# A change to a kernel

A Trainium2 kernel in raw Bass. Each change is traced through the code before it is run; then its result is given, and at the end why.

## The inputs

The reference program's inputs, by name, type and shape:

~~~text
x: float32 [2, 256, 128]
ctx_1024: float32 [2, 512, 128]
g_xattn: float32 [1]
g_ffn: float32 [1]
L0_xattn_Wq1: float32 [128, 512]
L0_xattn_Wk1: float32 [128, 512]
L0_xattn_Wv1: float32 [128, 512]
L0_xattn_Wk2: float32 [128, 512]
L0_xattn_Wv2: float32 [128, 512]
L0_xattn_Wo: float32 [512, 128]
L0_xattn_bo: float32 [128]
L0_ffn_gate_w: float32 [128, 8]
L0_ffn_gate_b: float32 [8]
L0_ffn_w1: float32 [8, 128, 512]
L0_ffn_b1: float32 [8, 512]
L0_ffn_w2: float32 [8, 512, 128]
L0_ffn_b2: float32 [8, 128]
L0_ffn_ws1: float32 [128, 512]
L0_ffn_bs1: float32 [512]
L0_ffn_ws2: float32 [512, 128]
L0_ffn_bs2: float32 [128]
~~~

## The kernel

This version passes the check below. Parts that the changes do not touch are left out, as marked.

~~~python
from contextlib import ExitStack
from math import log
import concourse.bass as bass
from concourse import mybir
F32 = mybir.dt.float32
F16 = mybir.dt.float16
ALU = mybir.AluOpType
ACT = mybir.ActivationFunctionType
AX_X = mybir.AxisListType.X
P = 128
B = 2
T1 = 256
T2 = 512
D = 128
HEADS = 8
DH = 64
INNER = HEADS * DH
PAIRS = HEADS // 2
KEYS = T1 + T2
KT = KEYS // P
QT = T1 // P
NT = B * QT
NH = B * HEADS
E = 8
NE = E + 1
HID = 512
HC = HID // P
NW = 6
WK2, WK1, WQ, WV2, WV1, WO = range(NW)
RING = 7
EORDER = [E] + list(range(E))
EPS = 1e-5
S_ACTV = 64.0
S_W = 1024.0
S_SCORE = S_ACTV * S_ACTV
SHIFT_ROW = S_SCORE
P_SCALE = S_ACTV
SHIFT_P = log(P_SCALE) * DH ** 0.5
NONE = -3.0e38
PICKED = 3.0e38
KT2 = 2
UPP = KT // KT2
NPAIR = B * PAIRS
NU = NPAIR * UPP
RINGP = 7
RINGE = 3
CHUNK0 = -(UPP + 1)
DOUBLE0 = 15
FFN0 = NU
NF = B * NE
STEPS = FFN0 + NF + 4
BIAS_STEP = 13
EARLY = 5
EARLY_HI_STEP = (4, 6, 8, 10)
EARLY_LO_STEP = (6, 8, 10, 12)
W1_STEP = {5: FFN0, 6: FFN0 + 1, 7: FFN0 + 4, 8: FFN0 + 5}
W2_STEP = {2: FFN0 + 2, 3: FFN0 + 3, 4: FFN0 + 6, 5: FFN0 + 7, 6: FFN0 + 8, 7: FFN0 + 9, 8: FFN0 + 10}
W1_LATE, W2_LATE = list(W1_STEP), list(W2_STEP)
TAIL_O0, TAIL_O1, TAIL_WO, TAIL_X, TAIL_GATE, TAIL_COMB, TAIL_B2 = TAIL_STAGES = range(7)
TAIL_STEP = [dict(zip(TAIL_STAGES, (16, 17, 19, 22, 23, 28, 29))),
             dict(zip(TAIL_STAGES, (27, 27, 28, 31, 32, 36, 37)))]
COMB_STEP = [26, 35]
IN_BANK6 = [(TAIL_O1, 1), (TAIL_COMB, 0), (TAIL_B2, 0)]
def tail_of(s):
    return [(b, t) for b in range(B) for t in TAIL_STAGES if TAIL_STEP[b][t] == s]
def chunk_of(s):
    p, c = divmod(s - CHUNK0, UPP)
    return (p, c) if 0 <= p < NPAIR else None
def shift_of(s):
    p, r = divmod(s + 1, UPP)
    return p if r == 0 and 0 <= p < NPAIR else None
def values_of(s):
    if s >= NU + 1:
        return NH - 2 + s - (NU + 1) if s <= NU + 2 else None
    p, r = divmod(s - (UPP + 2), UPP)
    return 2 * p + r if p >= 0 and r < 2 and p < NPAIR - 1 else None
PRE = [(("tc", 0), 0), (("tx", 0), 2), (("k", 0, 0), 4), (("q0", 0), 7), (("tx", 1), 6)]
LATE = {
# ... lines 79 to 95 left out
PLACED = PRE + [it for s in sorted(LATE) for it in LATE[s]]
ITEMS = [it for it, _ in PLACED]
BANK = [bank for _, bank in PLACED]
NI = len(ITEMS)
WARM_START, WARM_LAYERNORM, WARM_STEP = 14, 9, 12
HI_BY_DVE = [("q0", 0)]
LO_BY_POOL = [("k", 0, 0), ("v", 0, 0), ("k", 0, 1)]
RAW_SLOT = {("k", 0, 0): 2, ("v", 0, 0): 1, ("k", 0, 1): 2}
EVICTED = [it for it in ITEMS if it not in HI_BY_DVE]
LO_BY_DVE = [it for it in ITEMS if it[0] in ("k", "q", "q0", "v") and it not in LO_BY_POOL]
def late_items(s):
    n = len(PRE) + sum(len(LATE[r]) for r in LATE if r < s)
    return list(range(n, n + len(LATE.get(s, []))))
def items_at(s):
    if s >= 0:
        return late_items(s - 1)
    return [n for r in range(CHUNK0, 0) for n in late_items(r)] if s == -1 else []
def banks_of(n):
    return {BANK[n], BANK[n] + 1} if ITEMS[n][0] == "k" else {BANK[n]}
def last_in(n, bank):
    return max([m for m in range(n) if bank in banks_of(m)], default=None)
def score_buf(u):
    return 0 if u < DOUBLE0 else (u - DOUBLE0 + 1) % 2
def score_before(u):
    return max([v + 1 for v in range(u) if score_buf(v) == score_buf(u)], default=0)
LO_LAST = NU - 1
HB = 3
NHID = 3
FULL32 = [*range(NE), NF - 1]
SPLIT_HID = [k for k in range(NF) if k not in FULL32]
def hid_splits(k):
    return sum(1 for m in SPLIT_HID if m <= k)
def plan_misc():
    uses = []
    for s in range(STEPS):
        if s == BIAS_STEP:
            uses.append(("b1", 0))
        for b, t in tail_of(s):
            uses.append((t, b))
    return {u: n for n, u in enumerate(uses)}
MISC = plan_misc()
def same_bank_before(use):
    return max([n + 1 for u, n in MISC.items() if n < MISC[use] and (u in IN_BANK6) == (use in IN_BANK6)], default=0)
def block_kernel(nc, x, ctx_in, g_xattn, g_ffn, Wq1, Wk1, Wv1, Wk2, Wv2, Wo, bo,
                 gate_w, gate_b, w1, b1, w2, b2, ws1, bs1, ws2, bs2, out):
    stack = ExitStack()
    with stack:
        def sb(name, shape, dt):
            return stack.enter_context(nc.sbuf_tensor(name, shape, dt))
        def sem(name):
            return stack.enter_context(nc.semaphore(name))
# ... lines 147 to 150 left out
        ring = sb("ring", [P, RING, 2, 512], F32)
        wa = sb("wa", [P, NW, 512], F32)
        wf = sb("wf", [P, 2, NE, 2, 512], F16)
# ... lines 154 to 159 left out
        ctx_sb = [wf[:, b, E - 1, :, :].rearrange("p a n -> p (a n)").bitcast(F32).rearrange("p (t d) -> p t d", d=D)
                  for b in range(B)]
        qo = sb("qo", [P, 2, NT, INNER], F16)
        q_nat = qo[:, :, :, :].rearrange("p a (b t) n -> p a b (t n)", b=B).rearrange(
            "p a b (h n) -> p a b h n", h=PAIRS)
        oT = kflat.bitcast(F32)[:, 0:NT * INNER].rearrange("p (t n) -> p t n", t=NT)
        pick_q = sb("pick_q", [P, QT, P], F32)
        ones_row = sb("ones_row", [P, P], F16)
        shift = sb("shift", [P, 2, T1], F16)
        part = sb("part", [P, 2, 2, 2, QT], F32)
        nmax = sb("nmax", [P, 2, P], F32)
        v_hi = sb("v_hi", [P, B * KT, HEADS, DH + 1], F16)
        v_lo = sb("v_lo", [P, B * KT, HEADS, DH], F16)
        p_hi = sb("p_hi", [P, RINGP, 2, KT2 * T1], F16)
        p_lo = sb("p_lo", [P, RINGP, 2, KT2 * T1], F16)
        o_sb = sb("o_sb", [P, NT, INNER], F32)
        xn = sb("xn", [P, NT, D], F32)
        acc = sb("acc", [P, NT, D], F32)
        x2T = sb("x2T", [P, NT * P], F32)
        x2h = sb("x2h", [P, 2, NT * P], F16)
        zeros = sb("zeros", [P, 256], F16)
        ident = sb("ident", [P, P], F32)
        b1_rows = sb("b1_rows", [NE * HC, P], F32)
        b1T = sb("b1T", [P, NE * HC], F32)
        b2_rows = sb("b2_rows", [NE, D], F32)
        gw = sb("gw", [P, E], F32)
        gb = sb("gb", [P, E], F32)
        bo_sb = sb("bo_sb", [P, D], F32)
        gates = sb("gates", [P, 4], F32)
        scales = sb("scales", [P, 2], F32)
        rsum = sb("rsum", [P, NH, QT], F32)
        stats = sb("stats", [P, 2 * NT, 6], F32)
        mv = sb("mv", [P, 2 * NT, 2], F32)
        vare = sb("vare", [P, 2 * NT], F32)
        rstd = sb("rstd", [P, 2 * NT], F32)
        c_mhalf = sb("c_mhalf", [P, 2 * NT], F32)
        c_sw = sb("c_sw", [P, 1], F32)
        c_e = sb("c_e", [P, QT], F32)
        logit = sb("logit", [P, NT, 2 * E], F32)
        top8 = sb("top8", [P, NT, 8], F32)
        pick8 = sb("pick8", [P, NT, 8], F32)
        marked = sb("marked", [P, NT, 2 * E], F32)
        mask = sb("mask", [P, NT, E], F32)
# ... lines 203 to 212 left out
        banks = stack.enter_context(nc.psum_tensor("banks", [P, 8, 512], F32))
        def span(first, n):
            return banks[:, first:first + 2, :].rearrange("p a n -> p (a n)")[:, 0:n]
        def max_bank(p, c):
            return 2 if (p, c) == (0, 1) else 0
        def units(u):
            first = 2 + 2 * score_buf(u)
            return banks[:, first:first + 2, :]
# ... lines 221 to 223 left out
        def tail_bank(b, s):
            return banks[:, 6, :] if (s, b) in IN_BANK6 else misc
# ... lines 226 to 229 left out
        ld_f = [sem(f"ld_f{j}") for j in range(NE)]
# ... lines 231 to 247 left out
        shift_done = sem("shift_done")
        score_ps = sem("score_ps")
        exp_done = sem("exp_done")
        ph_act = sem("ph_act")
        pl_done = sem("pl_done")
        pd_done = sem("pd_done")
        pv_ps = sem("pv_ps")
        o_done = sem("o_done")
        misc_ps = sem("misc_ps")
        misc_hi = sem("misc_hi")
        misc_done = sem("misc_done")
        pick_done, gate_done, gate_sum = sem("pick_done"), sem("gate_done"), sem("gate_sum")
        comb_part, comb_ready = sem("comb_part"), sem("comb_ready")
        scales_done = sem("scales_done")
        e_scaled, e_hi, e_lo = sem("e_scaled"), sem("e_hi"), sem("e_lo")
        ed_lo = sem("ed_lo")
        hh_act = sem("hh_act")
        w1_hi, w1_lo = sem("w1_hi"), sem("w1_lo")
        w2_hi, w2_lo = sem("w2_hi"), sem("w2_lo")
        h_ps = sem("h_ps")
        gelu_done = sem("gelu_done")
        hh_done, hl_done = sem("hh_done"), sem("hl_done")
        y_ps = sem("y_ps")
        y_done = sem("y_done")
        stored = sem("stored")
        x_d = x.rearrange("b (t p) d -> b p t d", p=P)
        ctx_d = ctx_in.rearrange("b (t p) d -> b p t d", p=P)
        out_d = out.rearrange("b (t p) d -> b p t d", p=P)
        w_d = {WK2: Wk2, WK1: Wk1, WQ: Wq1, WV2: Wv2, WV1: Wv1}
        def ring_f(j):
            return ring[:, j % RING]
        def early_part(j):
            return 2 if j < 2 else 1
        def flat(ap):
            return ap.rearrange("p a n -> p (a n)")
        def wait_hi(engine, item):
            if item in HI_BY_DVE:
                engine.wait_ge(q0_hi, HI_BY_DVE.index(item) + 1)
            else:
                engine.wait_ge(item_hi, EVICTED.index(item) + 1)
        def wait_lo(engine, item):
            if item in LO_BY_POOL:
                engine.wait_ge(item_pl, LO_BY_POOL.index(item) + 1)
            else:
                engine.wait_ge(item_lo, LO_BY_DVE.index(item) + 1)
        def wait_read(engine, item):
            if item in LO_BY_POOL:
                engine.wait_ge(item_raw, LO_BY_POOL.index(item) + 1)
            elif item in LO_BY_DVE:
                engine.wait_ge(item_lo, LO_BY_DVE.index(item) + 1)
            else:
                engine.wait_ge(item_hi, EVICTED.index(item) + 1)
        def q_item(b, p):
            return ("q", p) if p > 0 else ("q0", b)
        def ctx_cols(b, t):
            return slice(b * T2 + t * P, b * T2 + (t + 1) * P)
        def item_out(n):
            kind = ITEMS[n][0]
            if kind in ("q0", "tx"):
                return banks[:, BANK[n], 0:T1]
            return span(BANK[n], KEYS) if kind == "k" else banks[:, BANK[n], :]
        def item_halves(item):
            kind = item[0]
            if kind == "k":
                return [k_nat[:, a, item[1], item[2], :] for a in range(2)]
            if kind == "q":
                return [q_nat[:, a, :, item[1], :] for a in range(2)]
            if kind == "q0":
                return [q_nat[:, a, item[1], 0, :] for a in range(2)]
            t = item[1] * KT + item[2]
            return [v_hi[:, t, :, 0:DH], v_lo[:, t, :, :]]
        def item_like(item, ap):
            if item[0] == "q":
                return ap.rearrange("p (b n) -> p b n", b=B)
            if item[0] == "v":
                return ap.rearrange("p (h d) -> p h d", d=DH)
            return ap
        def raw_of(item):
            return prob[:, RAW_SLOT[item], 0:KEYS if item[0] == "k" else INNER]
        block = stack.enter_context(nc.Block())
        @block.sync
        def _(sp):
            def load_a(w):
                if w == WO:
                    sp.dma_start(wa[:, w, :].rearrange("p (c n) -> p c n", n=D),
                                 Wo.rearrange("(c p) n -> p c n", p=P)).then_inc(ld_w[w], 16)
                else:
                    sp.dma_start(wa[:, w, :], w_d[w]).then_inc(ld_w[w], 16)
            def load_f(j):
                e = EORDER[j]
                slot = ring_f(j)
                src1, src2 = (ws1, ws2) if e == E else (w1[e], w2[e])
                if j >= RING:
                    sp.wait_ge(y_ps, j - RING + 1)
                sp.dma_start(slot[:, 0, :], src1).then_inc(ld_f[j], 16)
                sp.dma_start(slot[:, 1, :].rearrange("p (c n) -> p c n", n=D),
                             src2.rearrange("(c p) n -> p c n", p=P)).then_inc(ld_f[j], 16)
            for b in range(B):
                sp.dma_start(x_sb[:, QT * b:QT * b + QT, :], x_d[b]).then_inc(ld_x[b], 16)
# ... lines 347 to 353 left out
            sp.dma_start(gw[:, :], gate_w).then_inc(ld_rows, 16)
            sp.dma_start(b1_rows[0:E * HC, :], b1.rearrange("e (c p) -> (e c) p", p=P)).then_inc(ld_rows, 16)
            sp.dma_start(b1_rows[E * HC:, :], bs1.rearrange("(c p) -> c p", p=P)).then_inc(ld_rows, 16)
            sp.dma_start(b2_rows[0:E, :], b2).then_inc(ld_rows, 16)
            sp.dma_start(b2_rows[E:, :], bs2.rearrange("(a n) -> a n", a=1)).then_inc(ld_rows, 16)
            for j in range(1, NE):
                load_f(j)
            sp.wait_ge(y_done, QT * NE)
            sp.dma_start(out_d[0], acc[:, 0:QT, :]).then_inc(stored, 16)
            for t in range(QT):
                sp.wait_ge(y_done, QT * (NF - 1) + t + 1)
                sp.dma_start(out_d[1][:, t, :], acc[:, QT + t, :]).then_inc(stored, 16)
            sp.wait_ge(stored, 16 * (1 + QT))
        @block.gpsimd
        def _(pool):
            n = 0
            def link(ins):
                nonlocal n
                n += 1
                ins.then_inc(pool_chain, 1)
                pool.wait_ge(pool_chain, n)
            nc.gpsimd.memset(c_mhalf[:, :], -0.5).then_inc(consts, 1)
            link(nc.gpsimd.memset(ident[:, :], 0.0))
            nc.gpsimd.affine_select(out=ident[:, :], in_=ident[:, :], compare_op=ALU.not_equal, fill=1.0,
                                    base=0, pattern=[[-1, P]], channel_multiplier=1).then_inc(consts, 1)
            pool.wait_ge(consts, 2)
            link(nc.gpsimd.memset(pick_q[:, :, :], 0.0))
            for half in range(2):
                link(nc.gpsimd.affine_select(out=pick_q[:, :, :], in_=pick_q[:, :, :], compare_op=ALU.not_equal,
                                             fill=1.0 / SHIFT_ROW, base=-DH * half, pattern=[[-1, QT], [0, P]],
                                             channel_multiplier=1))
            nc.gpsimd.memset(nmax[:, :, :], 0.0).then_inc(consts, 1)
            nc.gpsimd.memset(ones_row[:, :], SHIFT_ROW).then_inc(consts, 1)
            for b in range(B):
                at = slice(QT * b, QT * b + QT)
                pool.wait_ge(var_ready, b + 1)
                nc.gpsimd.tensor_tensor(rstd[:, at], vare[:, at], c_mhalf[:, at], ALU.pow).then_inc(rstd_ready, 1)
            nc.gpsimd.memset(v_hi[:, :, :, DH:DH + 1], S_ACTV).then_inc(consts, 1)
            link(nc.gpsimd.memset(c_sw[:, :], S_W))
            link(nc.gpsimd.memset(c_e[:, :], 2.718281828459045))
            nc.gpsimd.memset(logit[:, :, :], NONE).then_inc(consts, 1)
            nc.gpsimd.memset(pick8[:, :, :], NONE).then_inc(consts, 1)
            nc.gpsimd.memset(comb[:, :, :], 1.0).then_inc(consts, 1)
            def early_hi(j):
                pool.wait_ge(ld_f[j], 32)
                n = early_part(j)
                nc.gpsimd.tensor_tensor(flat(wf[:, 0, EORDER[j], 0:n, :]), flat(ring_f(j)[:, 0:n, :]),
                                        c_sw[:, :].broadcast_to([P, n * 512]), ALU.mult).then_inc(e_hi, 1)
            def early_scaled(j):
                src = ring_f(j).rearrange("p a n -> p (a n)")
                pool.wait_ge(e_hi, j + 1)
                nc.gpsimd.tensor_tensor(src, src, c_sw[:, :].broadcast_to([P, 2 * 512]), ALU.mult).then_inc(e_scaled, 1)
            def early_lo(j):
                pool.wait_ge(e_scaled, j + 1)
                nc.gpsimd.tensor_tensor(wf[:, 1, EORDER[j], :, :].rearrange("p a n -> p (a n)"),
                                        ring_f(j).rearrange("p a n -> p (a n)"),
                                        wf[:, 0, EORDER[j], :, :].rearrange("p a n -> p (a n)"),
                                        ALU.subtract).then_inc(e_lo, 1)
            def item_lo_of(item):
                hi, lo = item_halves(item)
                pool.wait_ge(item_raw, LO_BY_POOL.index(item) + 1)
                nc.gpsimd.tensor_tensor(lo, item_like(item, raw_of(item)), hi, ALU.subtract).then_inc(item_pl, 1)
            def add_bias():
                pool.wait_ge(tanh_done, 1)
                pool.wait_ge(ld_bo, 16)
                link(nc.gpsimd.tensor_scalar(bo_sb[:, :], bo_sb[:, :], gates[:, 2:3], None, ALU.mult))
                pool.wait_ge(xn_ready, NT)
                for t in range(NT):
                    nc.gpsimd.tensor_tensor(x_sb[:, t, :], x_sb[:, t, :], bo_sb[:, :], ALU.add).then_inc(xb_done, 1)
            add_bias()
            item_lo_of(("k", 0, 0))
            item_lo_of(("v", 0, 0))
            early_hi(0)
            item_lo_of(("k", 0, 1))
            early_scaled(0)
            def prob_lo(u):
                pool.wait_ge(ph_act, u + 1)
                nc.gpsimd.tensor_tensor(p_lo[:, u % RINGP, :, :].rearrange("p a n -> p (a n)"), prob[:, u % RINGE, :],
                                        p_hi[:, u % RINGP, :, :].rearrange("p a n -> p (a n)"),
                                        ALU.subtract).then_inc(pl_done, 1)
            for i in range(STEPS):
                if 0 <= i - 1 < LO_LAST:
                    prob_lo(i - 1)
                if i == 1:
                    early_lo(0)
                if i in EARLY_HI_STEP:
                    early_hi(EARLY_HI_STEP.index(i) + 1)
                k = i - FFN0 - 1
                if k in SPLIT_HID:
                    pool.wait_ge(hh_done, hid_splits(k))
                    pool.wait_ge(hh_act, hid_splits(k))
                    nc.gpsimd.tensor_tensor(hid_lo[:, k % HB, :], hid[:, k % NHID, :], hid_hi[:, k % HB, :],
                                            ALU.subtract).then_inc(hl_done, 1)
                for b, s in tail_of(i - 1):
                    if s == TAIL_WO:
                        t = NT + QT * b
                        at = slice(QT * b, QT * b + QT)
                        pool.wait_ge(var_ready, B + b + 1)
                        link(nc.gpsimd.tensor_scalar(vare[:, t:t + QT], mv[:, t:t + QT, 1], EPS, None, ALU.add))
                        link(nc.gpsimd.tensor_tensor(rstd[:, t:t + QT], vare[:, t:t + QT], c_mhalf[:, t:t + QT],
                                                     ALU.pow))
                        link(nc.gpsimd.tensor_scalar(away[:, 0, at], mv[:, t:t + QT, 0], -1.0, None, ALU.mult))
                        nc.gpsimd.tensor_tensor(away[:, 1, at], away[:, 0, at], rstd[:, t:t + QT],
                                                ALU.mult).then_inc(rstd_ready, 1)
                    if s == TAIL_GATE:
                        at = slice(QT * b, QT * b + QT)
                        pool.wait_ge(pick_done, b + 1)
                        link(nc.gpsimd.tensor_tensor(gdiff[:, at], top8[:, at, 1], top8[:, at, 0], ALU.subtract))
                        link(nc.gpsimd.tensor_tensor(gexp[:, at], c_e[:, :], gdiff[:, at], ALU.pow))
# ... lines 463 to 466 left out
                        nc.gpsimd.tensor_tensor(first[:, at, :], first[:, at, :], mask[:, at, :],
                                                ALU.mult).then_inc(gate_done, 1)
        @block.scalar
        def _(act):
            act.dma_start(ctx_sb[0], ctx_d[0]).then_inc(ld_ctx[0], 16)
            act.dma_start(gates[:, 0:1], g_xattn.partition_broadcast(P)).then_inc(ld_small, 16)
            act.dma_start(gates[:, 1:2], g_ffn.partition_broadcast(P)).then_inc(ld_small, 16)
            act.dma_start(bo_sb[:, :], bo.partition_broadcast(P)).then_inc(ld_bo, 16)
            def tanh_gates():
                act.wait_ge(ld_small, 32)
                nc.scalar.activation(gates[:, 2:4], gates[:, 0:2], ACT.Tanh).then_inc(tanh_done, 1)
                act.wait_ge(tanh_done, 1)
                nc.scalar.activation(scales[:, 1:2], gates[:, 3:4], ACT.Copy, scale=1.0 / S_W).then_inc(scales_done, 1)
            def item_of(n):
                item = ITEMS[n]
                act.wait_ge(item_ps, n + 1)
                src = item_out(n)
                if item[0] == "tx":
                    dst, s = xT[:, item[1] * T1:(item[1] + 1) * T1], 1.0
                elif item[0] == "tc":
                    dst, s = cT[:, item[1] * T2:(item[1] + 1) * T2], 1.0
                else:
                    dst, s = item_halves(item)[0], S_ACTV
                    src = item_like(item, src)
                nc.scalar.activation(dst, src, ACT.Copy, scale=s).then_inc(item_hi, 1)
            def raw_item(item):
                n = ITEMS.index(item)
                act.wait_ge(item_hi, EVICTED.index(item) + 1)
                for m, other in enumerate(LO_BY_POOL[:LO_BY_POOL.index(item)]):
                    if RAW_SLOT[other] == RAW_SLOT[item]:
                        act.wait_ge(item_pl, m + 1)
                nc.scalar.activation(raw_of(item), item_out(n), ACT.Copy, scale=S_ACTV).then_inc(item_raw, 1)
            tanh_gates()
            for n in range(len(PRE)):
# ... lines 501 to 504 left out
            def exp_unit(u):
                act.wait_ge(score_ps, u + 1)
                if u >= RINGE:
                    act.wait_ge(pl_done, u - RINGE + 1)
                elif u in RAW_SLOT.values():
                    act.wait_ge(item_pl, max(m + 1 for m, it in enumerate(LO_BY_POOL) if RAW_SLOT[it] == u))
                nc.scalar.activation(prob[:, u % RINGE, :], units(u).rearrange("p a n -> p (a n)"), ACT.Exp,
                                     scale=DH ** -0.5 / S_SCORE).then_inc(exp_done, 1)
            def make_hi(u):
                act.wait_ge(exp_done, u + 1)
                if u >= RINGP:
                    act.wait_ge(pv_ps, 2 * QT * ((u - RINGP) // UPP + 1))
                nc.scalar.activation(p_hi[:, u % RINGP, :, :].rearrange("p a n -> p (a n)"), prob[:, u % RINGE, :],
                                     ACT.Copy).then_inc(ph_act, 1)
            def normal_rows(b):
                act.wait_ge(rstd_ready, B + b + 1)
                for t in range(QT * b, QT * b + QT):
                    nc.scalar.activation(xn[:, t, :], acc[:, t, :], ACT.Identity, bias=away[:, 1, t:t + 1],
                                         scale=rstd[:, NT + t:NT + t + 1]).then_inc(xn_ready, 1)
            def combine(b):
                act.wait_ge(gate_sum, b + 1)
                tiles = slice(QT * b, QT * b + QT)
                for t in range(QT * b, QT * b + QT):
                    nc.scalar.activation(comb[:, t, 0:E], first[:, t, :], ACT.Identity,
                                         scale=gtop[:, t, 0:1]).then_inc(comb_part, 1)
                act.wait_ge(comb_part, QT * (b + 1))
                nc.scalar.activation(comb_g[:, tiles, :], comb[:, tiles, :], ACT.Identity,
                                     scale=gates[:, 3:4]).then_inc(comb_ready, 1)
                nc.scalar.activation(comb_s[:, tiles, :], comb[:, tiles, :], ACT.Identity,
                                     scale=scales[:, 1:2]).then_inc(comb_ready, 1)
            for i in range(CHUNK0, STEPS):
                for b in range(B):
# ... lines 537 to 540 left out
                for b, s in tail_of(i - 1):
                    if s == TAIL_X:
                        act.wait_ge(misc_ps, MISC[(s, b)] + 1)
                        nc.scalar.activation(x2h[:, 0, b * T1:(b + 1) * T1], misc[:, 0:T1], ACT.Copy,
                                             scale=S_ACTV).then_inc(misc_hi, 1)
                if 0 <= i < NU:
                    exp_unit(i)
# ... lines 548 to 552 left out
                if i == -2:
                    raw_item(("k", 0, 1))
                k = i - FFN0
                if 0 <= k < NF:
                    e = EORDER[k % NE]
                    if k < 2:
                        act.wait_ge(pl_done, NU - 2 + k)
                    elif k == 2:
                        act.wait_ge(pd_done, 1)
                    elif k - NHID in FULL32:
                        act.wait_ge(y_ps, k - NHID + 1)
                    else:
                        act.wait_ge(hl_done, hid_splits(k - NHID))
                    for c in range(HC):
                        act.wait_ge(h_ps, HC // 2 * k + c // 2 + 1)
                        nc.scalar.activation(hid[:, k % NHID, c * T1:(c + 1) * T1],
                                             span(2 * (k % 2), HC * T1)[:, c * T1:(c + 1) * T1], ACT.Gelu,
                                             bias=b1T[:, e * HC + c:e * HC + c + 1],
                                             scale=1.0 / (S_ACTV * S_W)).then_inc(gelu_done, 1)
                    if k in SPLIT_HID:
                        act.wait_ge(y_ps, k - HB + 1)
                        act.wait_ge(gelu_done, HC * (k + 1))
                        cols = slice(HC // 2 * T1, HC * T1)
                        nc.scalar.activation(hid_hi[:, k % HB, cols], hid[:, k % NHID, cols], ACT.Copy).then_inc(hh_act, 1)
                for j in W1_LATE:
                    if W1_STEP[j] == i:
                        act.wait_ge(ld_f[j], 32)
                        nc.scalar.activation(wf[:, 0, EORDER[j], 0, :], ring_f(j)[:, 0, :], ACT.Copy,
                                             scale=S_W).then_inc(w1_hi, 1)
                for j in W2_LATE:
                    if W2_STEP[j] == i:
                        act.wait_ge(ld_f[j], 32)
                        nc.scalar.activation(wf[:, 0, EORDER[j], 1, :], ring_f(j)[:, 1, :], ACT.Copy,
                                             scale=S_W).then_inc(w2_hi, 1)
        @block.vector
        def _(dve):
            n_chain = 0
            n_mhi = 0
            def mark(ins):
                nonlocal n_chain
                n_chain += 1
                ins.then_inc(dve_chain, 1)
            def settle():
                dve.wait_ge(dve_chain, n_chain)
            def link(ins):
                mark(ins)
                settle()
            def row_statistics(src, first, tiles):
                for t in range(tiles):
                    mark(nc.vector.bn_stats(stats[:, first + t, :], src[:, t, :]))
# ... lines 603 to 612 left out
                nc.vector.tensor_scalar(vare[:, first:first + tiles], mv[:, first:first + tiles, 1], EPS, None,
                                        ALU.add).then_inc(var_ready, 1)
            def normalise_rows(src, first, tiles, phase):
                dve.wait_ge(rstd_ready, phase)
                for t in range(tiles):
                    nc.vector.tensor_scalar(xn[:, (first + t) % NT, :], src[:, t, :], mv[:, first + t, 0:1],
                                            rstd[:, first + t:first + t + 1], ALU.subtract,
                                            ALU.mult).then_inc(xn_ready, 1)
            def item_of(n):
                item = ITEMS[n]
                if item not in LO_BY_DVE:
                    return
                wait_hi(dve, item)
                hi, lo = item_halves(item)
                nc.vector.scalar_tensor_tensor(out=lo, in0=item_like(item, item_out(n)), scalar=S_ACTV, in1=hi,
                                               op0=ALU.mult, op1=ALU.subtract).then_inc(item_lo, 1)
            nc.vector.memset(zeros[:, :], 0.0).then_inc(zeros_ready, 1)
            for b in range(B):
                dve.wait_ge(ld_x[b], 16)
# ... lines 632 to 635 left out
            dve.wait_ge(item_ps, n + 1)
            nc.vector.tensor_scalar(item_halves(ITEMS[n])[0], item_out(n), S_ACTV, None, ALU.mult).then_inc(q0_hi, 1)
            item_of(n)
            def part_max(p, c):
                dve.wait_ge(max_ps, UPP * p + c + 1)
                if c < QT:
                    first = max_bank(p, c)
                    src, dst = banks[:, first:first + 2, :], part[:, p % 2, 0, :, c]
                else:
                    src, dst = banks[:, 0:2, :].rearrange("p h (q n) -> p h q n", q=QT), part[:, p % 2, 1, :, :]
                nc.vector.tensor_reduce(dst, src, AX_X, ALU.max).then_inc(part_done, 1)
            def whole_max(p):
                if p == 0:
                    dve.wait_ge(consts, 4)
                dve.wait_ge(part_done, UPP * (p + 1))
                nc.vector.tensor_reduce(nmax[:, p % 2, :].rearrange("p (h n) -> p h n", h=2)[:, :, 0:QT],
                                        part[:, p % 2, :, :, :].rearrange("p a h q -> p h q a"), AX_X, ALU.max,
                                        negate=True).then_inc(nmax_done, 1)
            def shift_out(p):
                dve.wait_ge(shift_ps, p + 1)
                if p >= 2:
                    dve.wait_ge(score_ps, UPP * (p - 1))
                nc.vector.scalar_tensor_tensor(
                    out=shift[:, p % 2, :].rearrange("p (q n) -> p q n", q=QT),
                    in0=shift_ps_rows.unsqueeze(1).broadcast_to([P, QT, P]), scalar=SHIFT_P * SHIFT_ROW,
                    in1=pick_q[:, :, :], op0=ALU.add, op1=ALU.mult).then_inc(shift_done, 1)
            def reciprocals(j):
                dve.wait_ge(pv_ps, QT * (j + 1))
                mark(nc.vector.reciprocal(rsum[:, j, :], o_ps[:, :, DH]))
            def normalise(j):
                b, h = divmod(j, HEADS)
                settle()
                nc.vector.tensor_tensor(o_sb[:, QT * b:QT * b + QT, h * DH:(h + 1) * DH], o_ps[:, :, 0:DH],
                                        rsum[:, j, :].unsqueeze(2).broadcast_to([P, QT, DH]),
                                        ALU.mult).then_inc(o_done, 1)
            def lo_of_misc(dst, hi, n, src=misc):
                nc.vector.scalar_tensor_tensor(out=dst, in0=src[:, 0:n], scalar=S_ACTV, in1=hi, op0=ALU.mult,
                                               op1=ALU.subtract).then_inc(misc_done, 1)
            def gate_sums(b):
                tiles = slice(QT * b, QT * b + QT)
                dve.wait_ge(gate_done, b + 1)
                link(nc.vector.tensor_reduce(gsum[:, tiles], first[:, tiles, :], AX_X, ALU.add))
                nc.vector.reciprocal(gtop[:, tiles, 0], gsum[:, tiles]).then_inc(gate_sum, 1)
            def tail(b, s):
# ... lines 680 to 688 left out
                elif s == TAIL_WO:
                    dve.wait_ge(xb_done, NT)
                    dve.wait_ge(tanh_done, 1)
                    nc.vector.scalar_tensor_tensor(
                        out=acc[:, tiles, :].rearrange("p t d -> p (t d)"), in0=misc[:, 0:QT * D],
                        scalar=gates[:, 2:3], in1=x_sb[:, tiles, :].rearrange("p t d -> p (t d)"),
                        op0=ALU.mult, op1=ALU.add).then_inc(misc_done, 1)
                    dve.wait_ge(misc_done, MISC[(s, b)] + 1)
                    row_statistics(acc[:, tiles, :], NT + QT * b, QT)
# ... lines 698 to 714 left out
                elif s == TAIL_COMB:
                    nc.vector.tensor_copy(combT[:, cols], tail_bank(b, s)[0:NE, 0:T1]).then_inc(misc_done, 1)
                elif s == TAIL_B2:
                    if TAIL_STEP[b][s] + 1 > FFN0 + 3:
                        dve.wait_ge(y_done, QT * (TAIL_STEP[b][s] + 1 - FFN0 - 3))
                    nc.vector.scalar_tensor_tensor(
                        out=acc[:, tiles, :].rearrange("p t d -> p (t d)"), in0=tail_bank(b, s)[:, 0:QT * D],
                        scalar=gates[:, 3:4], in1=acc[:, tiles, :].rearrange("p t d -> p (t d)"),
                        op0=ALU.mult, op1=ALU.add).then_inc(misc_done, 1)
                    dve.wait_ge(misc_done, MISC[(s, b)] + 1)
            def last_lo(u):
                dve.wait_ge(ph_act, u + 1)
                nc.vector.tensor_tensor(p_lo[:, u % RINGP, :, :].rearrange("p a n -> p (a n)"), prob[:, u % RINGE, :],
                                        p_hi[:, u % RINGP, :, :].rearrange("p a n -> p (a n)"),
                                        ALU.subtract).then_inc(pd_done, 1)
            def expert_lo(j, part):
                e = EORDER[j]
                return nc.vector.scalar_tensor_tensor(
                    out=flat(wf[:, 1, e, part, :]), in0=flat(ring_f(j)[:, part, :]), scalar=S_W,
                    in1=flat(wf[:, 0, e, part, :]), op0=ALU.mult, op1=ALU.subtract)
            for i in range(CHUNK0, STEPS):
                k = i - FFN0 - 1
                if k in SPLIT_HID:
                    dve.wait_ge(y_ps, k - HB + 1)
                    dve.wait_ge(gelu_done, HC * k + HC // 2)
                    cols = slice(0, HC // 2 * T1)
                    nc.vector.tensor_copy(hid_hi[:, k % HB, cols], hid[:, k % NHID, cols]).then_inc(hh_done, 1)
                if i >= 0:
                    for n in items_at(i):
# ... lines 744 to 761 left out
                if i < 0:
                    for n in items_at(i):
                        item_of(n)
                k = i - FFN0 - 3
                if 0 <= k < NF:
                    b, e = k // NE, EORDER[k % NE]
                    dve.wait_ge(y_ps, k + 1)
                    if k % NE == 0:
                        dve.wait_ge(comb_ready, 2 * (b + 1))
                    weight = comb_g if k in FULL32 and k % NE > 0 else comb_s
                    for t in range(QT):
                        if k >= 1:
                            dve.wait_ge(y_done, QT * (k - 1) + t + 1)
                        nc.vector.scalar_tensor_tensor(
                            out=acc[:, QT * b + t, :], in0=banks[:, 4 + k % 2, t * D:(t + 1) * D],
                            scalar=weight[:, QT * b + t, e:e + 1], in1=acc[:, QT * b + t, :],
                            op0=ALU.mult, op1=ALU.add).then_inc(y_done, 1)
                if i in EARLY_LO_STEP:
                    j = EARLY_LO_STEP.index(i) + 1
                    dve.wait_ge(e_hi, j + 1)
                    expert_lo(j, slice(0, early_part(j))).then_inc(ed_lo, 1)
                for j in W1_LATE:
                    if W1_STEP[j] == i - 1:
                        dve.wait_ge(w1_hi, W1_LATE.index(j) + 1)
                        expert_lo(j, slice(0, 1)).then_inc(w1_lo, 1)
                for j in W2_LATE:
                    if W2_STEP[j] == i - 1:
                        dve.wait_ge(w2_hi, W2_LATE.index(j) + 1)
                        expert_lo(j, slice(1, 2)).then_inc(w2_lo, 1)
                if i == BIAS_STEP:
                    dve.wait_ge(misc_ps, MISC[("b1", 0)] + 1)
                    nc.vector.tensor_copy(b1T[:, :], misc[:, 0:NE * HC]).then_inc(misc_done, 1)
        @block.tensor
        def _(pe):
            def three(dst, w, a, start=True, stop=True):
                nc.tensor.matmul(dst, w[0], a[0], start=start, stop=False)
                nc.tensor.matmul(dst, w[0], a[1], start=False, stop=False)
                return nc.tensor.matmul(dst, w[1], a[0], start=False, stop=stop)
            def keep_warm(n, bank):
                for _ in range(n):
                    nc.tensor.matmul(banks[:, bank, 0:256], zeros[:, 0:P], zeros[:, :],
                                     start=True, stop=True)
# ... lines 804 to 806 left out
            def read_out(n, banks):
                for m in sorted({last_in(n, bank) for bank in banks} - {None}):
                    wait_read(pe, ITEMS[m])
# ... lines 810 to 854 left out
            for n in range(len(PRE)):
                item_of(n)
            def q_of(p, half, hl, cols):
                b, pp = divmod(p, PAIRS)
                return q_nat[DH * half:DH * half + DH, hl, b, pp, cols]
            def k_of(p, half, hl, cols):
                b, pp = divmod(p, PAIRS)
                return k_nat[DH * half:DH * half + DH, hl, b, pp, cols]
# ... lines 863 to 886 left out
            def shift_row(p):
                pe.wait_ge(nmax_done, p + 1)
                if p == 0:
                    read_out(NI, [6])
                nc.tensor.transpose(shift_ps_rows, nmax[:, p % 2, :], ident[:, :]).then_inc(shift_ps, 1)
            def scores(u):
                p, third = divmod(u, UPP)
# ... lines 894 to 926 left out
            def bank_free(use):
                if same_bank_before(use) > 0:
                    pe.wait_ge(misc_done, same_bank_before(use))
                elif use not in IN_BANK6:
                    read_out(NI, [7])
# ... lines 932 to 958 left out
            def tail(b, s):
# ... lines 960 to 989 left out
                else:
                    for q in range(QT):
                        at = b * T1 + q * P
                        last = nc.tensor.matmul(tail_bank(b, s)[:, q * D:(q + 1) * D], combT[:, at:at + P], b2_rows[:, :],
                                                start=True, stop=True)
                last.then_inc(misc_ps, 1)
            for i in range(CHUNK0, STEPS):
                if 0 <= i < NU:
                    scores(i)
                k = i - FFN0
                if 0 <= k < NF:
                    b, e = k // NE, EORDER[k % NE]
                    if k == 0:
                        pe.wait_ge(part_done, UPP * NPAIR)
                    if k == 1:
                        pe.wait_ge(exp_done, NU)
                    if k >= 2:
                        pe.wait_ge(gelu_done, HC * (k - 1))
                    if k == 0:
                        pe.wait_ge(e_lo, 1)
                    elif k < EARLY:
                        pe.wait_ge(ed_lo, k)
                    elif k < NE:
                        pe.wait_ge(w1_lo, k - EARLY + 1)
                    if k % NE == 0:
                        pe.wait_ge(misc_done, MISC[(TAIL_X, b)] + 1)
                    tok = slice(b * T1, (b + 1) * T1)
                    for c in range(HC):
                        cols = slice(c * P, (c + 1) * P)
                        last = three(span(2 * (k % 2), HC * T1)[:, c * T1:(c + 1) * T1],
                                     (wf[:, 0, e, 0, cols], wf[:, 1, e, 0, cols]),
                                     (x2h[:, 0, tok], x2h[:, 1, tok]))
                        if c % 2 == 1:
                            last.then_inc(h_ps, 1)
                if values_of(i) is not None:
                    values(values_of(i))
                if shift_of(i) is not None:
                    shift_row(shift_of(i))
                if chunk_of(i) is not None:
                    max_chunk(*chunk_of(i))
                for n in late_items(i):
                    item_of(n)
                if i == -2:
                    pe.wait_ge(part_done, 2)
                    keep_warm(WARM_STEP, 2)
                k = i - FFN0 - 2
                if 0 <= k < NF:
                    e = EORDER[k % NE]
                    if k in FULL32:
                        pe.wait_ge(ld_f[k % NE], 32)
                        pe.wait_ge(gelu_done, HC * (k + 1))
                    else:
                        if k % NE in W2_LATE:
                            pe.wait_ge(w2_lo, W2_LATE.index(k % NE) + 1)
                        pe.wait_ge(hl_done, hid_splits(k))
                    if k >= 2:
                        pe.wait_ge(y_done, QT * (k - 1))
                    for q in range(QT):
                        for c in range(HC):
                            at = c * T1 + q * P
                            cols = slice(c * P, (c + 1) * P)
                            if k in FULL32:
                                last = nc.tensor.matmul(banks[:, 4 + k % 2, q * D:(q + 1) * D],
                                                        hid[:, k % NHID, at:at + P], ring_f(k % NE)[:, 1, cols],
                                                        start=(c == 0), stop=(c == HC - 1))
                                continue
                            last = three(banks[:, 4 + k % 2, q * D:(q + 1) * D],
                                         (hid_hi[:, k % HB, at:at + P], hid_lo[:, k % HB, at:at + P]),
                                         (wf[:, 0, e, 1, cols], wf[:, 1, e, 1, cols]),
                                         start=(c == 0), stop=(c == HC - 1))
                    last.then_inc(y_ps, 1)
                if i == BIAS_STEP:
                    pe.wait_ge(ld_rows, 96)
                    bank_free(("b1", 0))
                    nc.tensor.transpose(misc[:, 0:NE * HC], b1_rows[:, :],
                                        ident[0:NE * HC, 0:NE * HC]).then_inc(misc_ps, 1)
                for b, s in tail_of(i):
                    tail(b, s)
_INS = ['x', 'ctx_1024', 'g_xattn', 'g_ffn', 'L0_xattn_Wq1', 'L0_xattn_Wk1', 'L0_xattn_Wv1', 'L0_xattn_Wk2',
        'L0_xattn_Wv2', 'L0_xattn_Wo', 'L0_xattn_bo', 'L0_ffn_gate_w', 'L0_ffn_gate_b', 'L0_ffn_w1', 'L0_ffn_b1',
        'L0_ffn_w2', 'L0_ffn_b2', 'L0_ffn_ws1', 'L0_ffn_bs1', 'L0_ffn_ws2', 'L0_ffn_bs2']
_OUTS = [((B, T1, D), 'float32')]
def kernel(**inputs):
# ... lines 1073 to 1078 left out
    for name in _INS:
        a = _np.ascontiguousarray(inputs[name])
        arrays[f"in_{name}_dram"] = a
        args.append(nc.dram_tensor(f"in_{name}_dram", a.shape, _mybir.dt.from_np(a.dtype), kind="ExternalInput").ap())
    for i, (shape, dtype) in enumerate(_OUTS):
        dt = _mybir.dt.from_np(_np.dtype(dtype))
        args.append(nc.dram_tensor(f"out_{i}_dram", shape, dt, kind="ExternalOutput").ap())
# ... lines 1086 to 1090 left out
~~~

## The check

Each version is built for the chip and then run in the instruction-level simulator with its race detector on. The run must end, and the outputs must be finite and agree with the reference within bounds. A version can fail by a data race, a semaphore race, a deadlock, NaN or inf, wrong values, a read of memory that it has not written, or a refusal by the build. The simulator fills memory that was never written with NaN and refuses most reads of bytes that still belong to an earlier tile.

## Change 1, to the kernel above

~~~diff
--- before.py
+++ after.py
@@ -27,7 +27,7 @@
 HC = HID // P
 NW = 6
 WK2, WK1, WQ, WV2, WV1, WO = range(NW)
-RING = 7
+RING = 8
 EORDER = [E] + list(range(E))
 EPS = 1e-5
 S_ACTV = 64.0
@@ -50,9 +50,10 @@
 NF = B * NE
 STEPS = FFN0 + NF + 4
 BIAS_STEP = 13
-EARLY = 5
-EARLY_HI_STEP = (4, 6, 8, 10)
-EARLY_LO_STEP = (6, 8, 10, 12)
+H32 = (1, 2, 3, 4)
+EARLY = 1 + len(H32)
+H32_SPLIT = [(1, 0), (2, 0), (1, 1), (3, 0), (4, 0)]
+H32_STEP = [FFN0 + 2, FFN0 + 3, FFN0 + 5, FFN0 + 6, FFN0 + 7]
 W1_STEP = {5: FFN0, 6: FFN0 + 1, 7: FFN0 + 4, 8: FFN0 + 5}
 W2_STEP = {2: FFN0 + 2, 3: FFN0 + 3, 4: FFN0 + 6, 5: FFN0 + 7, 6: FFN0 + 8, 7: FFN0 + 9, 8: FFN0 + 10}
 W1_LATE, W2_LATE = list(W1_STEP), list(W2_STEP)
@@ -177,14 +178,14 @@
         acc = sb("acc", [P, NT, D], F32)
         x2T = sb("x2T", [P, NT * P], F32)
         x2h = sb("x2h", [P, 2, NT * P], F16)
-        zeros = sb("zeros", [P, 256], F16)
+        zeros = acc[:, 0, :].bitcast(F16)
         ident = sb("ident", [P, P], F32)
         b1_rows = sb("b1_rows", [NE * HC, P], F32)
         b1T = sb("b1T", [P, NE * HC], F32)
         b2_rows = sb("b2_rows", [NE, D], F32)
         gw = sb("gw", [P, E], F32)
         gb = sb("gb", [P, E], F32)
-        bo_sb = sb("bo_sb", [P, D], F32)
+        bo_sb = o_sb[:, 0, 0:D]
         gates = sb("gates", [P, 4], F32)
         scales = sb("scales", [P, 2], F32)
         rsum = sb("rsum", [P, NH, QT], F32)
@@ -260,7 +261,7 @@
         comb_part, comb_ready = sem("comb_part"), sem("comb_ready")
         scales_done = sem("scales_done")
         e_scaled, e_hi, e_lo = sem("e_scaled"), sem("e_hi"), sem("e_lo")
-        ed_lo = sem("ed_lo")
+        h32_hi, h32_scaled, h32_lo = sem("h32_hi"), sem("h32_scaled"), sem("h32_lo")
         hh_act = sem("hh_act")
         w1_hi, w1_lo = sem("w1_hi"), sem("w1_lo")
         w2_hi, w2_lo = sem("w2_hi"), sem("w2_lo")
@@ -276,8 +277,6 @@
         w_d = {WK2: Wk2, WK1: Wk1, WQ: Wq1, WV2: Wv2, WV1: Wv1}
         def ring_f(j):
             return ring[:, j % RING]
-        def early_part(j):
-            return 2 if j < 2 else 1
         def flat(ap):
             return ap.rearrange("p a n -> p (a n)")
         def wait_hi(engine, item):
@@ -396,9 +395,8 @@
             nc.gpsimd.memset(comb[:, :, :], 1.0).then_inc(consts, 1)
             def early_hi(j):
                 pool.wait_ge(ld_f[j], 32)
-                n = early_part(j)
-                nc.gpsimd.tensor_tensor(flat(wf[:, 0, EORDER[j], 0:n, :]), flat(ring_f(j)[:, 0:n, :]),
-                                        c_sw[:, :].broadcast_to([P, n * 512]), ALU.mult).then_inc(e_hi, 1)
+                nc.gpsimd.tensor_tensor(flat(wf[:, 0, EORDER[j], :, :]), flat(ring_f(j)),
+                                        c_sw[:, :].broadcast_to([P, 2 * 512]), ALU.mult).then_inc(e_hi, 1)
             def early_scaled(j):
                 src = ring_f(j).rearrange("p a n -> p (a n)")
                 pool.wait_ge(e_hi, j + 1)
@@ -409,6 +407,18 @@
                                         ring_f(j).rearrange("p a n -> p (a n)"),
                                         wf[:, 0, EORDER[j], :, :].rearrange("p a n -> p (a n)"),
                                         ALU.subtract).then_inc(e_lo, 1)
+            def split_after_use(m):
+                j, half = H32_SPLIT[m]
+                hi, lo, src = wf[:, 0, EORDER[j], half, :], wf[:, 1, EORDER[j], half, :], ring_f(j)[:, half, :]
+                if half == 0:
+                    pool.wait_ge(h_ps, HC // 2 * (j + 1))
+                else:
+                    pool.wait_ge(y_ps, j + 1)
+                nc.gpsimd.tensor_tensor(hi, src, c_sw[:, :].broadcast_to([P, 512]), ALU.mult).then_inc(h32_hi, 1)
+                pool.wait_ge(h32_hi, m + 1)
+                nc.gpsimd.tensor_tensor(src, src, c_sw[:, :].broadcast_to([P, 512]), ALU.mult).then_inc(h32_scaled, 1)
+                pool.wait_ge(h32_scaled, m + 1)
+                nc.gpsimd.tensor_tensor(lo, src, hi, ALU.subtract).then_inc(h32_lo, 1)
             def item_lo_of(item):
                 hi, lo = item_halves(item)
                 pool.wait_ge(item_raw, LO_BY_POOL.index(item) + 1)
@@ -436,8 +446,8 @@
                     prob_lo(i - 1)
                 if i == 1:
                     early_lo(0)
-                if i in EARLY_HI_STEP:
-                    early_hi(EARLY_HI_STEP.index(i) + 1)
+                if i in H32_STEP:
+                    split_after_use(H32_STEP.index(i))
                 k = i - FFN0 - 1
                 if k in SPLIT_HID:
                     pool.wait_ge(hh_done, hid_splits(k))
@@ -568,7 +578,7 @@
                         nc.scalar.activation(hid[:, k % NHID, c * T1:(c + 1) * T1],
                                              span(2 * (k % 2), HC * T1)[:, c * T1:(c + 1) * T1], ACT.Gelu,
                                              bias=b1T[:, e * HC + c:e * HC + c + 1],
-                                             scale=1.0 / (S_ACTV * S_W)).then_inc(gelu_done, 1)
+                                             scale=1.0 if k in H32 else 1.0 / (S_ACTV * S_W)).then_inc(gelu_done, 1)
                     if k in SPLIT_HID:
                         act.wait_ge(y_ps, k - HB + 1)
                         act.wait_ge(gelu_done, HC * (k + 1))
@@ -776,10 +786,6 @@
                             out=acc[:, QT * b + t, :], in0=banks[:, 4 + k % 2, t * D:(t + 1) * D],
                             scalar=weight[:, QT * b + t, e:e + 1], in1=acc[:, QT * b + t, :],
                             op0=ALU.mult, op1=ALU.add).then_inc(y_done, 1)
-                if i in EARLY_LO_STEP:
-                    j = EARLY_LO_STEP.index(i) + 1
-                    dve.wait_ge(e_hi, j + 1)
-                    expert_lo(j, slice(0, early_part(j))).then_inc(ed_lo, 1)
                 for j in W1_LATE:
                     if W1_STEP[j] == i - 1:
                         dve.wait_ge(w1_hi, W1_LATE.index(j) + 1)
@@ -1007,18 +1013,23 @@
                         pe.wait_ge(gelu_done, HC * (k - 1))
                     if k == 0:
                         pe.wait_ge(e_lo, 1)
-                    elif k < EARLY:
-                        pe.wait_ge(ed_lo, k)
+                    elif k in H32:
+                        pe.wait_ge(ld_f[k], 32)
                     elif k < NE:
                         pe.wait_ge(w1_lo, k - EARLY + 1)
+                    elif k - NE in H32:
+                        pe.wait_ge(h32_lo, H32_SPLIT.index((k - NE, 0)) + 1)
                     if k % NE == 0:
                         pe.wait_ge(misc_done, MISC[(TAIL_X, b)] + 1)
                     tok = slice(b * T1, (b + 1) * T1)
                     for c in range(HC):
                         cols = slice(c * P, (c + 1) * P)
-                        last = three(span(2 * (k % 2), HC * T1)[:, c * T1:(c + 1) * T1],
-                                     (wf[:, 0, e, 0, cols], wf[:, 1, e, 0, cols]),
-                                     (x2h[:, 0, tok], x2h[:, 1, tok]))
+                        dst = span(2 * (k % 2), HC * T1)[:, c * T1:(c + 1) * T1]
+                        if k in H32:
+                            last = nc.tensor.matmul(dst, ring_f(k)[:, 0, cols], x2T[:, tok], start=True, stop=True)
+                        else:
+                            last = three(dst, (wf[:, 0, e, 0, cols], wf[:, 1, e, 0, cols]),
+                                         (x2h[:, 0, tok], x2h[:, 1, tok]))
                         if c % 2 == 1:
                             last.then_inc(h_ps, 1)
                 if values_of(i) is not None:
@@ -1041,6 +1052,8 @@
                     else:
                         if k % NE in W2_LATE:
                             pe.wait_ge(w2_lo, W2_LATE.index(k % NE) + 1)
+                        elif (k % NE, 1) in H32_SPLIT:
+                            pe.wait_ge(h32_lo, H32_SPLIT.index((k % NE, 1)) + 1)
                         pe.wait_ge(hl_done, hid_splits(k))
                     if k >= 2:
                         pe.wait_ge(y_done, QT * (k - 1))
~~~

### Trace

1. The hunks in order:
   - `RING = 8`: `ring` gains one slot of 2·512·4 = 4096 B per partition, and slot = j % 8.
   - `H32 = (1,2,3,4)`, `EARLY = 5`, `H32_SPLIT`, `H32_STEP` = steps 26, 27, 29, 30, 31 (FFN0 = NU = 24). The early step tables go.
   - `zeros` becomes an F16 view of `acc[:, 0, :]`, and `bo_sb` becomes `o_sb[:, 0, 0:D]`.
   - `ed_lo` goes; `h32_hi`, `h32_scaled`, `h32_lo` come.
   - `early_part` goes; `early_hi` takes both halves.
   - Pool gains `split_after_use`, replacing the early calls.
   - The Gelu scale is 1.0 for k in H32.
   - DVE loses its early `expert_lo`.
   - PE computes h for k = 1..4 in fp32 from `ring` and `x2T`; waits on `ld_f` and `h32_lo` are added, and y gets one `h32_lo` wait.

2. Ring reuse. `if j >= RING: sp.wait_ge(y_ps, j - RING + 1)` now fires only for j=8: y_ps ≥ 1, slot 0. Slot 0 held j=0. Its readers are Pool (`early_hi`, `early_scaled`, `early_lo`, all before e_lo = 1, which PE awaits at k=0) and PE's y for k=0, which increments y_ps to 1. Slots 1..7 are loaded once. For k=17, `ring_f(17 % 9)` = slot 0, which holds expert j=8 in raw fp32, and its weight is `comb_g`. The reuse is ordered.

3. Space. Growth is 4096 − 512 (`zeros`) − 512 (`bo_sb`) = 3072 B. The definitions of `prob`, `hid`, `kflat`, `xT`, `cT` and others are left out, and aliases are in use, so no total can be formed. This stays a residual risk for a build refusal.

4. `zeros` in `acc`. Shape: 128 fp32 = 256 fp16, so `zeros[:, 0:P]` and `zeros[:, :]` fit. The writer is `nc.vector.memset(zeros[:, :], 0.0).then_inc(zeros_ready, 1)`. The printed reader is `keep_warm`, with a call at i == -2 and others in left-out start code. Does any later writer of `acc` overtake a reader? The first printed writer is TAIL_WO b=0 at step 19, reading `misc` that PE produced after keep_warm. The Trainium skill's TensorE page says matmuls start and complete in program order, so the WO matmul's misc_ps increment comes after every warm matmul. DVE's wait on misc_ps sits in a left-out part of `tail`, but reading that bank correctly needs it. The memset is ordered before that write through zeros_ready and PE.

5. `bo_sb` in `o_sb`. The bytes are tile 0, columns 0..127. Writers: the ACT-queue DMA (`ld_bo`), then the linked Pool multiply. Readers: four Pool adds incrementing `xb_done`. The next writer is `normalise(0)`, head 0 columns 0:64, then `normalise(1)`, 64:128. `values_of(5)` = 0, so it lands around step 5 or 6. DVE's `xb_done` wait is only at TAIL_WO, step 19. Can normalise overtake the adds?
   The chain: `add_bias()` precedes `item_lo_of(("k", 0, 0))` and the v item in Pool order. `exp_unit(1)` waits `item_pl` ≥ 2 and `exp_unit(2)` waits item_pl ≥ 3. `values(0)` consumes units 0..2, gives pv_ps, and `reciprocals` waits `pv_ps` ≥ QT·(j+1) before `normalise`.

6. The remaining link in that chain is between an add and a later Pool instruction's increment, with no wait on the adds. The skill's GPSIMD page warns that consecutive Pool instructions do not order the cores against each other. Completion, however, needs all eight cores done with their writes, and each core takes instructions strictly in order. When item_pl = 2 is posted, every core has finished its share of the adds. The hazard warned of (core A reading what core B is still writing) is not this one. So the WAR on `bo_sb` is closed by exp_unit's `item_pl` wait. Columns 0..127 are then fully rewritten by heads 0 and 1 before use.

7. Early path for j=0. Only `early_hi(0)` remains: e_hi = 1, `early_scaled` waits e_hi ≥ 1, `early_lo` waits e_scaled ≥ 1, PE waits e_lo ≥ 1. It already took two halves for j < 2. The removed DVE block took its `e_hi` waits with it, and PE's `ed_lo` waits are replaced. No printed waiter is stranded.

8. fp32 h for k = 1..4. `nc.tensor.matmul(dst, ring_f(k)[:, 0, cols], x2T[:, tok], ...)`: stationary [128,128], moving [128,256], both fp32; output is 256 fp32 columns, half a bank, legal. c=0 and c=1 share a bank, but each is a finished single-matmul group, so the second `start` clearing bits harms nothing. PE waits `ld_f[k]` ≥ 32, both loads.
   Who writes `x2T`? A left-out part of `tail`, under an unchanged name. The gate stage for b=0 is at step 23 and presumably reads it; k=0 also waits `misc_done` for TAIL_X. Its scale is not printed; being an fp32 copy beside `x2h`, which is separately scaled by S_ACTV, it is taken as unscaled. Then weights and activations are both unscaled and Gelu's `1.0 if k in H32` matches. k = 10..13 are not in H32 and keep 1/(S_ACTV·S_W), matching the split operands.

9. `split_after_use` against readers.
   - m=0, (1,0): h_ps ≥ 4. h_ps rises by 2 per k, so 4 means k=1's four chunks are complete.
   - m=1, (2,0): ≥ 6. m=3, (3,0): ≥ 8. m=4, (4,0): ≥ 10. Each is after PE's last read of half 0.
   - m=2, (1,1): y_ps ≥ 2, so y for k=1 has finished reading half 1.
   The in-place scale waits h32_hi ≥ m+1 and the subtraction waits h32_scaled ≥ m+1; one engine increments each, in order. ACT and DVE W2 work for j = 2, 3, 4 touches half 1 of those slots, while Pool scales half 0 only. For j=1 no W2 entry exists, so Pool alone converts half 1. All bytes are disjoint.

10. Consumers of the split. h: k=10 waits h32_lo ≥ 1, k=11 ≥ 2, k=12 ≥ 4, k=13 ≥ 5. k=9 uses j=0, done at e_lo. k=14..17 use W1 weights awaited at k=5..8 (w1_lo ≥ 1..4). y: k=10 waits index of (1,1) + 1 = 3; k=11..16 wait `w2_lo`; k=9 uses `early_lo`'s half 1. Every `wf` half has a writer before its first read. The `ctx_sb` alias lies at expert E-1 = 7, not 0..3.

11. Deadlock. Does Pool blocking on PE hold anything PE needs first? Pool step 26 needs PE step 25, 27 needs 26, 29 needs y for k=1 at PE step 27, 30 needs PE 27, and 31 needs PE 28. PE 28 needs gelu k=2, y_done for k=0 and comb for b=0, which come from Pool's gate work at step 24. Pool's WO work for b=1 at loop step 29 serves PE's TAIL_X at step 31; its gate work is at 33 and hid_lo starts at 34. No edge runs back from PE ≤ 28 to Pool ≥ 26. `ld_f[8]` needs y_ps ≥ 1, PE step 26, ahead of ACT's use at 29.

12. Pool operands are legal: SBUF only, `c_sw` broadcast to [P, 512], fp32 or fp16 in and fp16 or fp32 out, as in `early_hi`, `early_scaled` and `early_lo`. The three new semaphores replace one; the total is far below 256 from what is printed.

13. Weighing. No certain fault was found. The riskiest new access is `normalise(0)` writing `o_sb` over `bo_sb`, closed by `act.wait_ge(item_pl, ...)` in `exp_unit` together with Pool's in-order completion. A race report there ranks first among residual risks, then the 3 KiB of space and the unseen scale of `x2T`. The forecast is that the version passes.

Verdict before the run: it passes the check (chance of passing: 85 in 100).

### Result

The version passed the check. It also gave the right result on a Trainium2 chip.

## Why change 1 passed

A near version failed with a data race:

~~~text
RaceCondition: Single-core race (core 0)
WRITE(ring) without proper synchronization with prior op READ(ring) which is Pool instruction #68, but this WRITE is only synchronized with Pool instructions through #59. The current op is SDMA packets on HWDGE queue of SP (qSPDynamicHW) engines 0,1,2,3,4,5,6,7,8,9,10,11,12,13,14,15 (#31 on engine 0).
Prior Instruction I-219 :  PL TensorTensor wait:S[h32_scaled]>=1 out=[dt.float16@wf_set+9216:[[18432, 128], [1, 512]]] in=[dt.float32@ring_set+1024:[[7168, 128], [1, 512]], dt.float16@wf_set:[[18432, 128], [1, 512]]] op=AluOpType.subtract  update:S[h32_lo]++1
[cut]
~~~

From that version to this one:

~~~diff
--- before.py
+++ after.py
@@ -28,5 +28,5 @@
 NW = 6
 WK2, WK1, WQ, WV2, WV1, WO = range(NW)
-RING = 7
+RING = 8
 EORDER = [E] + list(range(E))
 EPS = 1e-5
@@ -179,5 +179,5 @@
         x2T = sb("x2T", [P, NT * P], F32)
         x2h = sb("x2h", [P, 2, NT * P], F16)
-        zeros = sb("zeros", [P, 256], F16)
+        zeros = acc[:, 0, :].bitcast(F16)
         ident = sb("ident", [P, P], F32)
         b1_rows = sb("b1_rows", [NE * HC, P], F32)
@@ -186,5 +186,5 @@
         gw = sb("gw", [P, E], F32)
         gb = sb("gb", [P, E], F32)
-        bo_sb = sb("bo_sb", [P, D], F32)
+        bo_sb = o_sb[:, 0, 0:D]
         gates = sb("gates", [P, 4], F32)
         scales = sb("scales", [P, 2], F32)
~~~

The easiest place to break was slot reuse in `ring`. The change makes Pool a late reader and in-place writer of the slots for j = 1 to 4 (`split_after_use`). The only guard on a reload is `sp.wait_ge(y_ps, j - RING + 1)`, which counts PE's y matmuls and here does not cover Pool's `split_after_use`. `RING = 8` keeps this right: only j = 8 reloads, into slot 0. `H32_SPLIT` never names j = 0. Pool's work on slot 0 ends with `early_lo(0)`, and PE waits `e_lo` before the y_ps ≥ 1 that SP awaits.

The near version has `RING = 7`. There j = 8 goes to slot 1 behind y_ps ≥ 2. The message names the Pool subtract at `ring_set+1024`, row length 7168: seven slots of 1024 elements, slot 1, half 0. Its wait `h32_scaled` ≥ 1 makes it m = 0, (1, 0). The overwriting SP DMA is likely `load_f(8)`'s first; its output is not printed. The split of (1, 1) itself starts only at y_ps ≥ 2, so it too was open (not run).

The rule comes from the message: a write must be synchronised with the prior read, here Pool's. The `zeros` and `bo_sb` hunks give back 1024 of the 4096 bytes of the eighth slot.

The trace in hindsight. The forecast was right. Step 2 decided it: j = 8 is the only reload, it takes slot 0, and "Slots 1..7 are loaded once"; step 9's Pool reads are safe only because of that. 

Step 13 ranked `bo_sb` as riskiest, while the near run broke in `ring`, which step 2 had closed. Step 3 formed no total, step 5 rested on the left-out `values`, step 4 on left-out start code and `tail`, and step 8 took the scale of `x2T` as a guess. The build and check settle the space, and the correct output supports the scale. The race detector reported nothing on the `zeros` and `bo_sb` aliases; the chip run gave the right result.

To carry over. When a change makes another engine read or rewrite a ring slot later than its old last reader, compute which slot each reload takes, and check that the reload's wait covers that engine too or that no reload takes those slots.
